# A change to a kernel

A Trainium2 kernel in raw Bass. Each change is traced through the code before it is run; then its result is given, and at the end why.

## The inputs

From the reference program:

~~~python
kernel_name = 'mk_decoder_preln_d1_seqx_r4_f2b62f'
~~~

The reference program's inputs, by name, type and shape:

~~~text
x: float32 [16, 128, 512]
ctx_2048: float32 [16, 128, 512]
mask_BxS2_ik0: int32 [16, 128]
L0_attn_time_maa_x: float32 [1, 1, 512]
L0_attn_time_maa_w: float32 [1, 1, 512]
L0_attn_time_maa_k: float32 [1, 1, 512]
L0_attn_time_maa_v: float32 [1, 1, 512]
L0_attn_time_maa_r: float32 [1, 1, 512]
L0_attn_time_maa_g: float32 [1, 1, 512]
L0_attn_time_maa_w1: float32 [512, 160]
L0_attn_time_maa_w2: float32 [5, 32, 512]
L0_attn_time_decay: float32 [1, 1, 512]
L0_attn_time_decay_w1: float32 [512, 64]
L0_attn_time_decay_w2: float32 [64, 512]
L0_attn_time_faaaa: float32 [8, 64]
L0_attn_W_r: float32 [512, 512]
L0_attn_W_k: float32 [512, 512]
L0_attn_W_v: float32 [512, 512]
L0_attn_W_g: float32 [512, 512]
L0_attn_W_o: float32 [512, 512]
L0_attn_ln_gamma: float32 [512]
L0_attn_ln_beta: float32 [512]
L0_xattn_Wq: float32 [512, 512]
L0_xattn_bq: float32 [512]
L0_xattn_Wk: float32 [512, 512]
L0_xattn_bk: float32 [512]
L0_xattn_Wv: float32 [512, 512]
L0_xattn_bv: float32 [512]
L0_xattn_Wo: float32 [512, 512]
L0_xattn_bo: float32 [512]
L0_xattn_ln_gamma: float32 [512]
L0_xattn_ln_beta: float32 [512]
L0_xattn_residual_scale: float32 []
L0_ffn_w1: float32 [2048, 512]
L0_ffn_b1: float32 [2048]
L0_ffn_w2: float32 [512, 2048]
L0_ffn_b2: float32 [512]
~~~

## The kernel

This version passes the check below. Parts that the changes do not touch are left out, as marked.

~~~python
from contextlib import ExitStack
import numpy as np
import concourse.bass as bass
from concourse import mybir
F32 = mybir.dt.float32
F32R = mybir.dt.float32r
BF16 = mybir.dt.bfloat16
I32 = mybir.dt.int32
I16 = mybir.dt.int16
ALU = mybir.AluOpType
ACT = mybir.ActivationFunctionType
AX_X = mybir.AxisListType.X
B, T, C = 16, 128, 512
P = 128
NC = C // P
# ... lines 16 to 21 stand in the diff
NF = FF // P
# ... lines 23 to 30 left out
def wide(ap, shape):
    return ap.to_broadcast(shape)
# ... lines 33 to 50 left out
def rwkv_phase(nc, a, x_out, persist):
    with ExitStack() as ctx:
        def sb(name, shape, dt=F32):
            return ctx.enter_context(nc.sbuf_tensor(name, shape, dt))
        semaphores = []
        def sem(name):
            semaphores.append(ctx.enter_context(nc.semaphore("r_" + name)))
# ... lines 58 to 68 stand in the diff
        gamma = sb("gamma", [P, NC])
        beta = sb("beta", [P, NC])
        vmean = sb("vmean", [P, NC * H])
        ident = sb("ident", [P, P])
# ... lines 73 to 75 left out
        xt = sb("xt", [P, 2, C])
# ... lines 77 to 83 stand in the diff
        stf = sb("stf", [P, 2, 6])
        mvf = sb("mvf", [P, 2, 2])
# ... lines 86 to 104 stand in the diff
        L = ctx.enter_context(nc.psum_tensor("L", [P, 2 * C], F32))
        wload = {n: sem(f"wload_{n}") for n in "krvgo"}
        wsplit_hi = sem("wsplit_hi")
        wsplit_lo = sem("wsplit_lo")
        cload = sem("cload")
        cload_late = sem("cload_late")
        setup = sem("setup")
        zeroed = sem("zeroed")
# ... lines 113 to 119 left out
        xnT_ready = sem("xnT_ready")
# ... lines 121 to 127 stand in the diff
        hi_ready = sem("hi_ready")
# ... lines 129 to 134 left out
        g_done, k_done, v_done, r_done = (sem(f"{n}_done") for n in "gkvr")
        g_tanh = sem("g_tanh")
        g_ready, k_ready, v_ready, r_ready = (sem(f"{n}_ready") for n in "gkvr")
        rk_ready = sem("rk_ready")
# ... lines 139 to 141 left out
        R_up = sem("R_up")
        K_up = sem("K_up")
        D_up = sem("D_up")
# ... lines 145 to 147 left out
        y_ready = sem("y_ready")
# ... lines 149 to 151 left out
        y_squared = sem("y_squared")
        y_sums = sem("y_sums")
# ... lines 154 to 157 left out
        z_gated = sem("z_gated")
        y_turned = sem("y_turned")
        zh_ready = sem("zh_ready")
        zl_ready = sem("zl_ready")
        o_done = sem("o_done")
        xr_in = sem("xr_in")
        x1_ready = sem("x1_ready")
        x1_out = sem("x1_out")
        wch_in = sem("wch_in")
        wch_used = sem("wch_used")
# ... lines 168 to 187 stand in the diff
            return t[:, :, :].rearrange("p k (b t) -> p (k b) t", b=2)
# ... lines 189 to 191 left out
        with nc.Block() as block:
            @block.sync
            def _(sp):
                sp.dma_start(xt[:, :, :], x_v[0]).then_inc(x_in, 16)
# ... lines 196 to 204 stand in the diff
                sp.dma_start(tdec[:, :], a["tdec"]).then_inc(cload_late, 16)
                sp.dma_start(masks[:, :, :], a["masks"]).then_inc(cload_late, 16)
# ... lines 207 to 235 stand in the diff
                for n in "kr":
                    pool.dma_start(chunks(stage[n]), weights_v[n]).then_inc(wload[n], 16)
                def up(r, i):
# ... lines 239 to 248 stand in the diff
                        for i in range(6):
# ... lines 250 to 252 left out
                        pool.tensor_tensor(PY[:, :, :].rearrange("p k t -> p (k t)").rearrange("p (g n) -> p g n", n=N),
                                           V[:, :, :].rearrange("p b (h n) -> p (b h) n", n=N),
# ... lines 255 to 267 stand in the diff
                pool.wait_ge(cload, 4 * 16)
                run(step)
            @block.scalar
            def _(act):
                def split_weight(n):
                    act.wait_ge(wload[n], 16)
# ... lines 274 to 283 stand in the diff
                    if p > 0:
                        act.wait_ge({"k": k_done, "v": v_done, "g": g_done, "r": r_done}[n], p)
# ... lines 286 to 289 left out
                def step(n, p, q, r):
# ... lines 291 to 297 left out
                    if f:
# ... lines 299 to 301 left out
                        else:
                            act.wait_ge(zeroed, 1)
                        act.activation(xn_now(), X1[:, :].rearrange("p (g t) -> p g t", t=T), ACT.Copy).then_inc(xnT_ready, 1)
# ... lines 305 to 345 stand in the diff
                            act.activation(D[:, 2 * T * k:2 * T * (k + 1)].rearrange("p (b t) -> p b t", b=2),
                                           X2[:, :].rearrange("p (b k t) -> p k b t", b=2, k=NC)[:, k, :, :], ACT.Exp,
# ... lines 348 to 359 left out
                    if t_:
                        act.wait_ge(z_gated, r + 1)
                        if s_:
                            act.wait_ge(r_done, q + 1)
                        elif r == PAIRS - 1:
# ... lines 365 to 371 stand in the diff
                            act.wait_ge(y_done, q)
                            act.wait_ge(bonus_v, q)
                        act.activation(V[:, :, :].rearrange("p b c -> p (b c)"), X0[:, :], ACT.Copy).then_inc(v_ready, 1)
                    if first:
# ... lines 376 to 382 stand in the diff
                            act.wait_ge(z_gated, q)
                        act.activation(S[:, :, :].rearrange("p k t -> p (k t)"), X0[:, :], ACT.Tanh, scale=0.5).then_inc(g_tanh, 1)
# ... lines 385 to 391 left out
            def _(pe):
# ... lines 393 to 405 stand in the diff
                    for k in range(NC):
# ... lines 407 to 416 left out
                    return mm
# ... lines 418 to 426 stand in the diff
                            pe.wait_ge(x1_ready, r)
                    elif i > 1 or r > 0:
                        pe.wait_ge(A_part, STEPS * r + i - 1)
                    ps = level_ps(i)
# ... lines 431 to 440 stand in the diff
                    if t_:
                        if r == 0:
# ... lines 443 to 449 stand in the diff
                                               start=True, stop=True)
                        mm.then_inc(bonus_done, 1)
                    if f:
                        pe.wait_ge(xn_ready, 2 * (p + 1))
# ... lines 454 to 460 stand in the diff
# ... lines 461 to 463 left out
                    if s_:
                        if q == 0:
                            pe.wait_ge(wsplit_lo, 1)
# ... lines 467 to 473 stand in the diff
                    if s_:
# ... lines 475 to 477 left out
                    if s_:
                        channel_major("k", X0, 2)
# ... lines 480 to 488 stand in the diff
                    if s_:
# ... lines 490 to 497 stand in the diff
# ... lines 498 to 510 left out
                    if t_:
                        level(r, 6)
                        pe.wait_ge(A_part, STEPS * (r + 1))
# ... lines 514 to 524 stand in the diff
# ... lines 525 to 536 left out
                        for k in range(NC):
                            for b in range(2):
                                rows = slice(D_DECAY * b, D_DECAY * b + D_DECAY)
# ... lines 540 to 542 left out
# ... lines 543 to 549 stand in the diff
                    if t_:
# ... lines 551 to 557 left out
                    if s_:
# ... lines 559 to 565 stand in the diff
                    if s_:
# ... lines 567 to 570 left out
                        for m in range(NC):
# ... lines 572 to 578 stand in the diff
                            pe.wait_ge(wsplit_lo, 5)
# ... lines 580 to 586 left out
            def _(dve):
# ... lines 588 to 609 left out
                def maa_x(p):
# ... lines 611 to 613 left out
# ... lines 614 to 620 stand in the diff
# ... lines 621 to 626 left out
                    else:
# ... lines 628 to 638 stand in the diff
                    dve.wait_ge(hi_ready, 4 * p + j)
                    xh, xl = half["wkvgr"[j]]
# ... lines 641 to 648 stand in the diff
# ... lines 649 to 651 left out
                    dve.wait_ge(level_done, STEPS * r + i + 1)
# ... lines 653 to 667 stand in the diff
                    accept(i)
                heads = [P, 2 * H, N]
                def by_head(t):
                    return t[:, :, :].rearrange("p b (h n) -> p (b h) n", n=N)
                def y_front(r):
# ... lines 673 to 683 stand in the diff
                    dve.wait_ge(y_rstd, r + 1)
                    dve.tensor_tensor(by_head(y), by_head(y), wide(sm[:, 2, :].unsqueeze(2), heads), ALU.mult).then_inc(y_scaled, 1)
# ... lines 686 to 692 stand in the diff
                    dve.tensor_reduce(vmean[:, :], per_head, AX_X, ALU.add).then_inc(v_sums, 1)
                    dve.wait_ge(v_sums, 1)
                    dve.tensor_scalar(vmean[:, :], vmean[:, :], 1.0 / N, None, ALU.mult).then_inc(v_means, 1)
# ... lines 696 to 702 stand in the diff
                    dve.tensor_scalar(gamma[:, :], gamma[:, :], 0.5, None, ALU.mult).then_inc(setup, 1)
                    dve.tensor_scalar(beta[:, :], beta[:, :], 0.5, None, ALU.mult).then_inc(setup, 1)
                def step(n, p, q, r):
                    first = p == 0
                    f, s_, t_ = p is not None, q is not None, r is not None
# ... lines 708 to 713 left out
                    if f:
                        maa_x(p)
                        if first:
# ... lines 717 to 728 stand in the diff
# ... lines 729 to 740 left out
                    if f:
                        mix(p, 2)
# ... lines 743 to 752 stand in the diff
# ... lines 753 to 767 left out
# ... lines 768 to 785 stand in the diff
    with ExitStack() as ctx:
        def sb(name, shape, dt=F32):
            return ctx.enter_context(nc.sbuf_tensor(name, shape, dt))
        semaphores = []
        def sem(name):
            semaphores.append(ctx.enter_context(nc.semaphore("c_" + name)))
            return semaphores[-1]
# ... lines 793 to 817 left out
        K = sb("Kx", [P, NC, 2 * T])
# ... lines 819 to 827 left out
        xr = sb("cxr", [P, 2, C])
        wch = sb("cwch", [P, FF])
# ... lines 830 to 832 left out
        S = ctx.enter_context(nc.psum_tensor("Sc", [P, 4, C], F32))
        wload = {n: sem(f"wload_{n}") for n in "qkvo"}
        wsplit_hi = sem("wsplit_hi")
        wsplit_lo = sem("wsplit_lo")
        cload = sem("cload")
        cload_late = sem("cload_late")
        setup = sem("setup")
        wsum_done = sem("wsum_done")
        x_in, ctx_in, xr_in, x2_out, wch_in = (sem(n) for n in ("x_in", "ctx_in", "xr_in", "x2_out", "wch_in"))
# ... lines 842 to 846 left out
        q_ready, k_ready = sem("q_ready"), sem("k_ready")
# ... lines 848 to 862 left out
        x_v = x_out.rearrange("(n b) t c -> n t b c", b=2)
        ctx_v = a["ctx"].rearrange("(n b) t c -> n t b c", b=2)
        weights_v = {n: a["X" + n].rearrange("(k p) c -> p k c", p=P) for n in "qkvo"}
        E_flat = E[:, :, :, :, :].rearrange("p b j k t -> p (b j k t)")
        stage = {"q": E_flat[:, 0:NC * C], "k": E_flat[:, NC * C:], "v": E_flat[:, 0:NC * C], "o": E_flat[:, NC * C:]}
# ... lines 868 to 870 left out
        def chunks(t):
            return t.rearrange("p (k c) -> p k c", k=NC)
# ... lines 873 to 1147 left out
                    dve.tensor_scalar(below[:, :], wch[:, :], persist["bounds"][:, bass.ds(p + PAIRS, 1)], None, ALU.is_lt).then_inc(below_ready, 1)
# ... lines 1149 to 1212 left out
                        dve.tensor_scalar(persist["bounds"][:, at:at + 4], wide(ws[:, w:w + 1], [P, 4]), 0.5 - side, None, ALU.mult).then_inc(setup, 1)
                run_pipeline(dve, step, PAIRS, 4)
        clear(nc, semaphores)
def ffn_phase(nc, a, x_out, persist):
    with ExitStack() as ctx:
        def sb(name, shape, dt=F32):
            return ctx.enter_context(nc.sbuf_tensor(name, shape, dt))
        def sem(name):
            return ctx.enter_context(nc.semaphore("f_" + name))
# ... lines 1222 to 1246 left out
        xr = [sb(f"fxr{n}", [P, C]) for n in range(2)]
# ... lines 1248 to 1256 left out
        cload, biases_in, b1_in, rows_in = (sem(n) for n in ("cload", "biases_in", "b1_in", "rows_in"))
        x_in = [sem(f"x_in{n}") for n in range(2)]
        xr_in = [sem(f"xr_in{n}") for n in range(2)]
        out_out = [sem(f"out_out{n}") for n in range(2)]
        s_ident, s_unit, s_zero, s_b1 = (sem(n) for n in ("ident", "unit", "zero", "b1"))
# ... lines 1262 to 1268 left out
        x_v = x_out
# ... lines 1270 to 1493 left out
def decoder_layer(nc, a, out):
# ... lines 1495 to 1501 stand in the diff
        ffn_phase(nc, a, out, persist)
def kernel(**inputs):
    import concourse.bacc as bacc
    from concourse.bass_utils import run_bass_kernel_spmd
    def attn(name):
        return np.asarray(inputs["L0_attn_" + name])
    def chunked(v):
        v = np.asarray(v).reshape(-1, NC, P)
        return np.ascontiguousarray(v.transpose(2, 0, 1))
# ... lines 1511 to 1515 left out
    w1, w2 = np.asarray(inputs["L0_ffn_w1"]), np.asarray(inputs["L0_ffn_w2"])
    arrays = {
# ... lines 1518 to 1521 left out
        "w1": attn("time_maa_w1"),
# ... lines 1523 to 1529 stand in the diff
        "wff": np.concatenate([w1.T.reshape(NC, P, FF),
# ... lines 1531 to 1553 left out
~~~

## The check

Each version is built for the chip and then run in the instruction-level simulator with its race detector on. The run must end, and the outputs must be finite and agree with the reference within bounds. A version can fail by a data race, a semaphore race, a deadlock, NaN or inf, wrong values, a read of memory that it has not written, or a refusal by the build. The simulator fills memory that was never written with NaN and refuses most reads of bytes that still belong to an earlier tile. The race detector takes semaphore waits and drains, with what follows from them, as order. Queue order serves between TensorE's matmuls and transposes, except in the row-tile case below; on another engine it does not order a compute instruction's write after an earlier compute instruction's read, whatever the distance. It also counts as data races, when nothing orders them, two engines on one PSUM bank and 32-partition quadrant, reads included; two matmuls from different row tiles of one tiling mode into one bank and quadrant; and two Pool instructions in which different Q7 cores both read or both write the same 16 partitions, the cores being counted from each operand's start partition. A wait on an engine's compute instruction covers its earlier compute instructions. Most reads of SBUF or PSUM bytes last written under another tensor's name are refused, padding included.

## Change 1, to the kernel above

~~~diff
--- before.py
+++ after.py
@@ -16,6 +16,7 @@
 PAIRS = B // 2
 H, N = 8, 64
 D_MIX, D_DECAY = 32, 64
+MIX_ROWS = 3 * D_MIX + 2
 LEVELS = [1, 2, 4, 8, 16, 32, 64]
 XH, XD = 16, 32
 FF = 2048
@@ -58,11 +59,10 @@
             return semaphores[-1]
         W = {n: (sb(f"W{n}h", [P, NC, C], F32R), sb(f"W{n}l", [P, NC, C], F32R)) for n in "rkvgo"}
         w1 = sb("w1", [P, NC, 5 * D_MIX])
-        w2a = sb("w2a", [4 * D_MIX, C])
-        w2b = sb("w2b", [D_MIX, C])
+        w2s = sb("w2s", [MIX_ROWS, 5, C], F32R)
         wd1 = sb("wd1", [P, NC, D_DECAY])
         wd2 = sb("wd2", [2 * D_DECAY, C])
-        maa = sb("maa", [P, 6, NC])
+        maa = sb("maa", [P, NC])
         tdec = sb("tdec", [P, NC])
         usel = sb("usel", [P, NC, 2])
         bonus = sb("bonus", [P, NC])
@@ -77,7 +77,9 @@
         xnT = sb("xnT", [P, NC, 2, T + 1])
         xx = sb("xx", [P, NC, 2 * T])
         a4 = sb("a4", [P, 2 * T])
-        a1 = sb("a1", [D_MIX, 2 * T])
+        ah = sb("ah", [P, 2 * T], F32R)
+        al = sb("al", [P, 2 * T], F32R)
+        stack = sb("stack", [MIX_ROWS, 5, 2 * T], F32R)
         aw = [sb(f"aw{s}", [2 * D_DECAY, T]) for s in range(2)]
         xf = [sb(f"xf{s}", [P, NC, 2 * T]) for s in range(2)]
         half = {n: (sb(f"x{n}h", [P, NC, 2 * T], F32R), sb(f"x{n}l", [P, NC, 2 * T], F32R)) for n in "kvgr"}
@@ -86,19 +88,16 @@
         vef = sb("vef", [P, 2])
         rsf = sb("rsf", [P, 2])
         S = sb("S", [P, NC, 2 * T])
-        z = sb("z", [P, NC, 2 * T])
-        R = sb("R", [P, 2 * NC, T])
-        K = [sb(f"K{s}", [P, NC * 2 * T]) for s in range(2)]
+        R = sb("R", [P, 2 * NC, 2, T])
+        K = sb("K", [P, 2, NC * 2 * T])
         V = sb("V", [P, 2, C])
-        D = sb("D", [P, 2 * NC * 2 * T])
+        D = sb("D", [P, 3 * NC * T])
         PY = sb("PY", [P, NC, 2 * T])
         dg = sb("dg", [P, 2 * H])
-        A = sb("A", [P, 2, 2, NC, T])
+        A = sb("A", [P, 2, NC, 2, T])
         y = sb("y", [P, 2, C])
-        ysq = sb("ysq", [P, 2, C])
         sm = sb("sm", [P, 3, 2 * H])
-        xr = sb("xr", [P, 2, C])
-        wch = sb("wch", [P, FF // 2])
+        wch = sb("wch", [P, FF // 4])
         X0 = ctx.enter_context(nc.psum_tensor("X0", [P, 2 * C], F32))
         X1 = ctx.enter_context(nc.psum_tensor("X1", [P, 2 * C], F32))
         X2 = ctx.enter_context(nc.psum_tensor("X2", [P, 2 * C], F32))
@@ -121,7 +120,15 @@
         xx_ready = sem("xx_ready")
         xxx_ready = sem("xxx_ready")
         a_done = sem("a_done")
-        a_ready = sem("a_ready")
+        a_tanh = sem("a_tanh")
+        a_hi = sem("a_hi")
+        a_lo = sem("a_lo")
+        stacked = sem("stacked")
+        g_stacked = sem("g_stacked")
+        w2_in = sem("w2_in")
+        w2_hi, w2_lo = sem("w2_hi"), sem("w2_lo")
+        w2_stacked = sem("w2_stacked")
+        ones_ready = sem("ones_ready")
         m_done = sem("m_done")
         mix_ready = sem("mix_ready")
         xf_ready = sem("xf_ready")
@@ -168,20 +175,29 @@
         x_v = a["x"].rearrange("(n b) t c -> n t b c", b=2)
         o_v = x_out.rearrange("(n b) t c -> n t b c", b=2)
         weights_v = {n: a["W" + n].rearrange("(k p) c -> p k c", p=P) for n in "kgvro"}
-        A_flat = A[:, :, :, :, :].rearrange("p a b k t -> p (a b k t)")
-        stage = {"k": A_flat, "r": D[:, :], "v": A_flat, "g": D[:, :], "o": A_flat}
+        A_flat = A[:, :, :, :, :].rearrange("p b k a t -> p (b k a t)")
+        K_flat = K[:, :, :].rearrange("p s n -> p (s n)")
+        ysq = PY[:, :, :].rearrange("p k t -> p (k t)").rearrange("p (b c) -> p b c", b=2)
+        z = y[:, :, :].rearrange("p b c -> p (b c)").rearrange("p (k t) -> p k t", k=NC)
+        w2_pieces = ((PY[:, :, :].rearrange("p k t -> p (k t)"), half["v"][0], half["r"][0], 0, 2),
+                     (y[:, :, :].rearrange("p b c -> p (b c)"), half["v"][1], half["r"][1], 2, 4),
+                     (S[:, :, :].rearrange("p k t -> p (k t)"), half["g"][0], half["g"][1], 4, 5))
+        stage = {"k": A_flat, "r": K_flat, "v": A_flat, "g": K_flat, "o": A_flat}
         split_order = "krvgo"
         STEPS = len(LEVELS)
         def chunks(t):
             return t.rearrange("p (k c) -> p k c", k=NC)
-        D_at = [sum(2 * NC * T >> j for j in range(i)) for i in range(STEPS)]
+        def D_all(i):
+            at = 2 * NC * T * (i % 2)
+            return D[:, at:at + (2 * NC * T >> i)]
         def level_D(i, side):
-            n = 2 * NC * T >> i
-            return D[:, D_at[i]:D_at[i] + n].rearrange("p (n two) -> p n two", two=2)[:, :, side]
+            return D_all(i).rearrange("p (n two) -> p n two", two=2)[:, :, side]
+        def R_head(par):
+            return R[N * par:N * par + N, :, par, :]
         def tokens(t, i, side):
             return t.rearrange("p (n two m) -> p n two m", two=2, m=LEVELS[i])[:, :, side, :]
         def level_ps(i):
-            return (L, X2)[i % 2][:, :].rearrange("p (a b k t) -> p a b k t", a=2, b=2, k=NC)
+            return (L, X2)[i % 2][:, :].rearrange("p (b k a t) -> p b k a t", a=2, b=2, k=NC)
         def xn_now():
             return xnT[:, :, :, 1:T + 1].rearrange("p k b t -> p (k b) t")
         def eights(t):
@@ -196,9 +212,12 @@
                 sp.dma_start(ident[:, :], a["ident"]).then_inc(cload, 16)
                 sp.dma_start(mhalf[:, :], a["mhalf"]).then_inc(cload, 16)
                 sp.dma_start(w1[:, :, :], a["w1"].rearrange("(k p) f -> p k f", p=P)).then_inc(cload, 16)
-                sp.dma_start(maa[:, :, :], a["maa"]).then_inc(cload, 16)
-                sp.dma_start(w2a[:, :], a["w2"][0:4 * D_MIX, :]).then_inc(cload_late, 16)
-                sp.dma_start(w2b[:, :], a["w2"][4 * D_MIX:5 * D_MIX, :]).then_inc(cload_late, 16)
+                sp.dma_start(maa[:, :], a["maa"]).then_inc(cload, 16)
+                for raw, _, _, j0, j1 in w2_pieces:
+                    piece = raw[0:D_MIX, 0:C * (j1 - j0)].rearrange("d (j c) -> d j c", c=C)
+                    sp.dma_start(piece, a["w2"].rearrange("(j d) c -> d j c", d=D_MIX)[:, j0:j1, :]).then_inc(w2_in, 16)
+                    sp.dma_start(raw[D_MIX:D_MIX + 1, 0:C * (j1 - j0)].rearrange("d (j c) -> d j c", c=C),
+                                 a["maar"].rearrange("(d j) c -> d j c", d=1)[:, j0:j1, :]).then_inc(w2_in, 16)
                 sp.dma_start(wd1[:, :, :], a["wd1"].rearrange("(k p) f -> p k f", p=P)).then_inc(cload_late, 16)
                 sp.dma_start(wd2[0:D_DECAY, :], a["wd2"]).then_inc(cload_late, 16)
                 sp.dma_start(wd2[D_DECAY:2 * D_DECAY, :], a["wd2"]).then_inc(cload_late, 16)
@@ -207,29 +226,32 @@
                 sp.dma_start(gamma[:, :], a["gamma"]).then_inc(cload_late, 16)
                 sp.dma_start(beta[:, :], a["beta"]).then_inc(cload_late, 16)
                 sp.dma_start(bonus[:, :], a["u"]).then_inc(cload_late, 16)
+                def load_part(p, part):
+                    if p > 0 or part > 0:
+                        sp.wait_ge(wch_used, 4 * p + part)
+                    sp.dma_start(wch[:, :], a["wff"][p, :, FF // 4 * part:FF // 4 * (part + 1)]).then_inc(wch_in, 16)
                 def step(n, p, q, r):
-                    if r is not None:
-                        if r > 0:
-                            sp.wait_ge(x1_ready, r)
-                            sp.dma_start(o_v[r - 1], xr[:, :, :]).then_inc(x1_out, 16)
-                            sp.wait_ge(x1_out, 16 * r)
-                        sp.dma_start(xr[:, :, :], x_v[r]).then_inc(xr_in, 16)
+                    if r is not None and r > 0:
+                        sp.wait_ge(x1_ready, r)
+                        sp.dma_start(o_v[r - 1], y[:, :, :]).then_inc(x1_out, 16)
                     if n is not None and n > 0:
                         sp.wait_ge(xn_turned, n)
                         sp.dma_start(xt[:, :, :], x_v[n]).then_inc(x_in, 16)
+                    if p == 0:
+                        for i, w in enumerate("vgo"):
+                            sp.wait_ge(wsplit_lo, i + 1)
+                            sp.dma_start(chunks(stage[w]), weights_v[w]).then_inc(wload[w], 16)
                     if p is not None:
-                        if p > 0:
-                            sp.wait_ge(wch_used, 2 * p)
-                        sp.dma_start(wch[:, :], a["wff"][p, :, 0:FF // 2]).then_inc(wch_in, 16)
-                        if p == 0:
-                            for i, w in enumerate("vgo"):
-                                sp.wait_ge(wsplit_lo, i + 1)
-                                sp.dma_start(chunks(stage[w]), weights_v[w]).then_inc(wload[w], 16)
-                        sp.wait_ge(wch_used, 2 * p + 1)
-                        sp.dma_start(wch[:, :], a["wff"][p, :, FF // 2:]).then_inc(wch_in, 16)
+                        for part in range(3):
+                            load_part(p, part)
+                    if r is not None:
+                        sp.wait_ge(zl_ready, r + 1)
+                        sp.dma_start(y[:, :, :], x_v[r]).then_inc(xr_in, 16)
+                    if p is not None:
+                        load_part(p, 3)
                 run(step)
                 sp.wait_ge(x1_ready, PAIRS)
-                sp.dma_start(o_v[PAIRS - 1], xr[:, :, :]).then_inc(x1_out, 16)
+                sp.dma_start(o_v[PAIRS - 1], y[:, :, :]).then_inc(x1_out, 16)
                 sp.wait_ge(x1_out, 16 * PAIRS)
             @block.gpsimd
             def _(pool):
@@ -239,10 +261,11 @@
                     pool.wait_ge(level_done, STEPS * r + i + 1)
                     if i == 0:
                         pool.wait_ge(decay_ready, r + 1)
+                        pool.wait_ge(rk_ready, r + 1)
                     else:
                         pool.wait_ge(D_up, 5 * r + i)
                         pool.wait_ge(K_up, 6 * r + i)
-                    left = tokens(K[r % 2][:, :], i, 0)
+                    left = tokens(K[:, r % 2, :], i, 0)
                     pool.tensor_tensor(left, left, wide(level_D(i, 1).unsqueeze(2), left.shape), ALU.mult).then_inc(K_up, 1)
                 def step(n, p, q, r):
                     if r is not None:
@@ -255,13 +278,16 @@
                                            wide(dg[:, :].unsqueeze(2), [P, 2 * H, N]), ALU.mult).then_inc(bonus_v, 1)
                         pool.wait_ge(y_var, r + 1)
                         pool.tensor_tensor(sm[:, 2, :], sm[:, 1, :], mhalf[:, 0:2 * H], ALU.pow).then_inc(y_rstd, 1)
-                    if q is not None:
-                        pool.wait_ge(k_ready, q + 1)
-                        pool.wait_ge(r_ready, q + 1)
-                        if q > 0:
-                            pool.wait_ge(y_ready, q)
-                        pool.tensor_tensor(PY[:, :, :].rearrange("p k t -> p (k t)"), R[:, :, :].rearrange("p g t -> p (g t)"),
-                                           K[q % 2][:, :], ALU.mult).then_inc(rk_ready, 1)
+                    if p == 0:
+                        pool.wait_ge(w2_hi, 3)
+                        pool.wait_ge(w2_lo, 3)
+                        for _, high, low, j0, j1 in w2_pieces:
+                            for at, src in ((0, high), (D_MIX, high), (2 * D_MIX, low)):
+                                pool.dma_start(w2s[at:at + D_MIX, j0:j1, :].rearrange("d j c -> d (j c)"),
+                                             src[0:D_MIX, :, :].rearrange("d k t -> d (k t)")[:, 0:C * (j1 - j0)]).then_inc(w2_stacked, 16)
+                            for at, src in ((3 * D_MIX, high), (3 * D_MIX + 1, low)):
+                                pool.dma_start(w2s[at:at + 1, j0:j1, :].rearrange("d j c -> d (j c)"),
+                                             src[D_MIX:D_MIX + 1, :, :].rearrange("d k t -> d (k t)")[:, 0:C * (j1 - j0)]).then_inc(w2_stacked, 16)
                     if n is not None:
                         pool.wait_ge(var_eps, n + 1)
                         pool.tensor_tensor(rsf[:, :], vef[:, :], mhalf[:, 0:2], ALU.pow).then_inc(rstd, 1)
@@ -274,10 +300,33 @@
                     if n == "v":
                         act.wait_ge(v_centered, 1)
                     act.activation(W[n][0][:, :, :], chunks(stage[n]), ACT.Copy).then_inc(wsplit_hi, 1)
-                def abs_sum(p, half_chunk):
-                    act.wait_ge(wch_in, 32 * p + 16 * (half_chunk + 1))
-                    act.activation(wch[:, :], wch[:, :], ACT.Abs,
-                                   accum_out=persist["abs_sum"][:, p * 2 + half_chunk:p * 2 + half_chunk + 1]).then_inc(wch_used, 1)
+                def abs_sum(p, part):
+                    act.wait_ge(wch_in, 64 * p + 16 * (part + 1))
+                    at = 4 * p + part
+                    act.activation(wch[:, :], wch[:, :], ACT.Abs, accum_out=persist["abs_sum"][:, at:at + 1]).then_inc(wch_used, 1)
+                def stack_rows(j, at, src):
+                    act.activation(stack[at:at + D_MIX, j, :], src[D_MIX * j:D_MIX * j + D_MIX, :], ACT.Copy).then_inc(stacked, 1)
+                def stack_inputs(p):
+                    act.wait_ge(a_done, p + 1)
+                    if p > 0:
+                        act.wait_ge(m_done, 5 * p)
+                        act.wait_ge(g_stacked, 3 * p)
+                    act.activation(a4[:, :], X1[:, 0:2 * T], ACT.Tanh).then_inc(a_tanh, 1)
+                    act.wait_ge(a_tanh, 2 * p + 1)
+                    act.activation(ah[:, :], a4[:, :], ACT.Copy).then_inc(a_hi, 1)
+                    stack_rows(0, 0, a4)
+                    stack_rows(0, 2 * D_MIX, a4)
+                    act.wait_ge(a_lo, p + 1)
+                    stack_rows(0, D_MIX, al.bitcast(F32))
+                    for j in range(1, 4):
+                        stack_rows(j, 0, a4)
+                        stack_rows(j, 2 * D_MIX, a4)
+                        stack_rows(j, D_MIX, al.bitcast(F32))
+                    act.wait_ge(stacked, 12 * (p + 1))
+                    act.activation(a4[0:D_MIX, :], X1[0:D_MIX, C:C + 2 * T], ACT.Tanh).then_inc(a_tanh, 1)
+                    act.wait_ge(a_tanh, 2 * (p + 1))
+                    for at in (0, 2 * D_MIX):
+                        act.activation(stack[at:at + D_MIX, 4, :], a4[0:D_MIX, :], ACT.Copy).then_inc(g_stacked, 1)
                 def hi(p, j):
                     n = "wkvgr"[j]
                     act.wait_ge(xf_ready, 5 * p + j + 1)
@@ -305,41 +354,45 @@
                         if first:
                             split_weight("k")
                             split_weight("r")
+                            for i, (raw, high, _, j0, j1) in enumerate(w2_pieces):
+                                act.wait_ge(w2_in, 6 * 16)
+                                act.activation(high[0:D_MIX + 1, :, :].rearrange("d k t -> d (k t)")[:, 0:C * (j1 - j0)],
+                                               raw[0:D_MIX + 1, 0:C * (j1 - j0)], ACT.Copy).then_inc(w2_hi, 1)
                     if s_:
                         act.wait_ge(k_done, q + 1)
-                        if q > 1:
+                        if q == 0:
+                            act.wait_ge(wsplit_lo, 4)
+                        elif q > 1:
                             act.wait_ge(level_done, STEPS * (q - 1))
-                            act.wait_ge(rk_ready, q - 1)
-                        act.activation(K[q % 2][:, :], X0[:, :], ACT.Copy).then_inc(k_ready, 1)
-                    if f:
-                        act.wait_ge(a_done, p + 1)
-                        if p > 0:
-                            act.wait_ge(m_done, 5 * p)
-                        act.activation(a4[:, :], X1[:, 0:2 * T], ACT.Tanh).then_inc(a_ready, 1)
-                        act.activation(a1[:, :], X1[0:D_MIX, C:C + 2 * T], ACT.Tanh).then_inc(a_ready, 1)
+                        act.activation(K[:, q % 2, :], X0[:, :], ACT.Copy).then_inc(k_ready, 1)
+                    if f:
+                        stack_inputs(p)
                         act.wait_ge(wd1_done, p + 1)
                         if p > 1:
                             act.wait_ge(wd2_done, p - 1)
                         act.activation(aw[p % 2][:, :], X1[:, 0:T], ACT.Tanh).then_inc(aw_ready, 1)
                         hi(p, 1)
                         abs_sum(p, 0)
+                        abs_sum(p, 1)
                     if t_:
                         act.wait_ge(y_ready, r + 1)
-                        act.activation(ysq[:, :, :], y[:, :, :], ACT.Square).then_inc(y_squared, 1)
+                        act.activation(ysq, y[:, :, :], ACT.Square).then_inc(y_squared, 1)
                     if first:
                         split_weight("v")
                     if s_:
                         act.wait_ge(r_done, q + 1)
                         if q > 0:
                             act.wait_ge(level_done, STEPS * q)
-                            act.wait_ge(rk_ready, q)
-                        act.activation(R[:, :, :].rearrange("p g t -> p (g t)"), X1[:, :], ACT.Copy).then_inc(r_ready, 1)
+                        else:
+                            act.wait_ge(zeroed, 2)
+                        for par in range(2):
+                            act.activation(R_head(par), X1[N * par:N * par + N, :].rearrange("p (g t) -> p g t", t=T), ACT.Copy).then_inc(r_ready, 1)
                         act.wait_ge(wd2_done, q + 1)
                         if q == 0:
                             act.wait_ge(wsplit_lo, 4)
-                            act.wait_ge(cload_late, 10 * 16)
+                            act.wait_ge(cload_late, 8 * 16)
                         else:
-                            act.wait_ge(R_up, 6 * q)
+                            act.wait_ge(R_up, 12 * q)
                             act.wait_ge(K_up, 6 * q)
                             act.wait_ge(D_up, 5 * q)
                         for k in range(NC):
@@ -365,7 +418,7 @@
                             act.wait_ge(r_done, PAIRS)
                         if r > 0:
                             act.wait_ge(o_done, r)
-                        act.activation(half["r"][0][:, :, :], z[:, :, :], ACT.Copy).then_inc(zh_ready, 1)
+                        act.activation(half["r"][0][:, :, :], z, ACT.Copy).then_inc(zh_ready, 1)
                     if s_:
                         act.wait_ge(v_done, q + 1)
                         if q > 0:
@@ -376,7 +429,8 @@
                         split_weight("g")
                     if f:
                         hi(p, 2)
-                        abs_sum(p, 1)
+                        abs_sum(p, 2)
+                        abs_sum(p, 3)
                     if s_:
                         act.wait_ge(g_done, q + 1)
                         if q > 0:
@@ -393,13 +447,18 @@
                 def turn(out, in_):
                     return pe.transpose(out, in_, ident[:, :])
                 def mix(p, j, ps):
+                    if j == 0:
+                        if p == 0:
+                            pe.wait_ge(w2_stacked, 15 * 16)
+                            pe.wait_ge(ones_ready, 1)
+                        pe.wait_ge(stacked, 12 * p + 3)
+                    elif j == 1:
+                        pe.wait_ge(stacked, 12 * (p + 1))
+                    elif j == 3:
+                        pe.wait_ge(g_stacked, 3 * (p + 1))
+                    at = (0, 1, 2, 4, 3)[j]
                     for k in range(NC):
-                        if j == 3:
-                            w, x = w2b[:, P * k:P * k + P], a1[:, :]
-                        else:
-                            at = D_MIX * min(j, 3)
-                            w, x = w2a[at:at + D_MIX, P * k:P * k + P], a4[at:at + D_MIX, :]
-                        mm = pe.matmul(ps[:, 2 * T * k:2 * T * (k + 1)], w, x, start=True, stop=True)
+                        mm = pe.matmul(ps[:, 2 * T * k:2 * T * (k + 1)], w2s[:, at, P * k:P * k + P], stack[:, at, :], start=True, stop=True)
                     mm.then_inc(m_done, 1)
                 def channel_major(n, ps, m):
                     xh, xl = half[n]
@@ -418,9 +477,9 @@
                 def level(r, i):
                     if i == 0:
                         pe.wait_ge(k_ready, r + 1)
-                        pe.wait_ge(r_ready, r + 1)
+                        pe.wait_ge(r_ready, 2 * (r + 1))
                     else:
-                        pe.wait_ge(R_up, 6 * r + i)
+                        pe.wait_ge(R_up, 12 * r + 2 * i)
                         pe.wait_ge(K_up, 6 * r + i)
                     if i == 1:
                         if r > 0:
@@ -431,10 +490,8 @@
                     for b in range(2):
                         for k in range(NC):
                             g = 2 * k + b
-                            for par in range(2):
-                                rows = slice(N * par, N * par + N)
-                                mm = pe.matmul(ps[:, par, b, k, :], K[r % 2][rows, T * g:T * g + T], tokens(R[rows, g, :], i, 1),
-                                               start=True, stop=True)
+                            mm = pe.matmul(ps[:, b, k, :, :].rearrange("p a t -> p (a t)"), K[:, r % 2, T * g:T * g + T],
+                                           tokens(R[:, g, :, :].rearrange("p a t -> p (a t)"), i, 1), start=True, stop=True)
                     mm.then_inc(level_done, 1)
                 def step(n, p, q, r):
                     f, s_, t_ = p is not None, q is not None, r is not None
@@ -443,7 +500,7 @@
                             pe.wait_ge(setup, 5)
                         pe.wait_ge(rk_ready, r + 1)
                         if r + 1 < PAIRS:
-                            pe.wait_ge(mix_ready, 5 * NC * (r + 2))
+                            pe.wait_ge(mix_ready, 5 * (r + 2))
                         for b in range(2):
                             for k in range(NC):
                                 mm = pe.matmul(X1[:, H * b + 2 * k:H * b + 2 * k + 2], PY[:, k, T * b:T * b + T], usel[:, k, :],
@@ -454,7 +511,7 @@
                         if t_:
                             pe.wait_ge(bonus_ready, r + 1)
                         elif p > 0:
-                            pe.wait_ge(mix_ready, 5 * NC * p)
+                            pe.wait_ge(mix_ready, 5 * p)
                         for k in range(NC):
                             for b in range(2):
                                 mm = turn(X1[:, (2 * k + b) * T:(2 * k + b + 1) * T], xt[:, b, P * k:P * k + P])
@@ -467,7 +524,7 @@
                         else:
                             pe.wait_ge(g_ready, q)
                         pe.wait_ge(lo_ready, 4 * q + 1)
-                        pe.wait_ge(mix_ready, 5 * NC * q + 3 * NC)
+                        pe.wait_ge(mix_ready, 5 * q + 3)
                         channel_major("k", X0, 0)
                     if t_:
                         level(r, 1)
@@ -480,9 +537,10 @@
                     if f:
                         pe.wait_ge(xxx_ready, NC * (p + 1))
                         pe.wait_ge(xnT_ready, p + 1)
-                        for out, c0, c1 in ((X1[:, 0:2 * T], 0, 4 * D_MIX), (X1[0:D_MIX, C:C + 2 * T], 4 * D_MIX, 5 * D_MIX)):
-                            for k in range(NC):
-                                mm = pe.matmul(out, w1[:, k, c0:c1], xf[0][:, k, :], start=k == 0, stop=k == NC - 1)
+                        for k in range(NC):
+                            pe.matmul(X1[:, 0:2 * T], w1[:, k, 0:4 * D_MIX], xf[0][:, k, :], start=k == 0, stop=k == NC - 1)
+                        for k in range(NC):
+                            mm = pe.matmul(X1[0:D_MIX, C:C + 2 * T], w1[:, k, 4 * D_MIX:5 * D_MIX], xf[0][:, k, :], start=k == 0, stop=k == NC - 1)
                         mm.then_inc(a_done, 1)
                     if t_:
                         level(r, 3)
@@ -490,8 +548,8 @@
                         channel_major("k", X0, 3).then_inc(k_done, 1)
                     if f:
                         if p == 0:
-                            pe.wait_ge(cload_late, 10 * 16)
-                        pe.wait_ge(a_ready, 2 * (p + 1))
+                            pe.wait_ge(cload_late, 8 * 16)
+                        pe.wait_ge(a_tanh, 2 * (p + 1))
                         mix(p, 0, X1)
                     if t_:
                         level(r, 4)
@@ -514,11 +572,11 @@
                         pe.wait_ge(v_ready, r + 1)
                         for b in range(2):
                             for h in range(H):
-                                mm = pe.matmul(X2[:, C * b + N * h:C * b + N * h + N], A[:, h % 2, b, h // 2, :],
+                                mm = pe.matmul(X2[:, C * b + N * h:C * b + N * h + N], A[:, b, h // 2, h % 2, :],
                                                V[:, b, N * h:N * h + N], start=True, stop=True)
                         mm.then_inc(y_done, 1)
                     if f:
-                        pe.wait_ge(mix_ready, 5 * NC * p + 2 * NC)
+                        pe.wait_ge(mix_ready, 5 * p + 2)
                         mix(p, 2, X0)
                     if s_:
                         pe.wait_ge(lo_ready, 4 * (q + 1))
@@ -543,7 +601,7 @@
                         if q == 0:
                             pe.wait_ge(wsplit_lo, 3)
                         if f:
-                            pe.wait_ge(mix_ready, 5 * NC * p + 3 * NC)
+                            pe.wait_ge(mix_ready, 5 * p + 3)
                         else:
                             pe.wait_ge(k_ready, q + 1)
                         token_major("v", half["v"], X0, 0)
@@ -559,7 +617,8 @@
                         token_major("v", half["v"], X0, 1).then_inc(v_done, 1)
                     if f:
                         if s_:
-                            pe.wait_ge(r_ready, q + 1)
+                            pe.wait_ge(r_ready, 2 * (q + 1))
+                            pe.wait_ge(rk_ready, q + 1)
                         else:
                             pe.wait_ge(aw_ready, p + 1)
                         mix(p, 3, X1)
@@ -572,7 +631,7 @@
                             mm = channel_major("g", X0, m)
                         mm.then_inc(g_done, 1)
                     if f:
-                        pe.wait_ge(mix_ready, 5 * NC * p + 4 * NC)
+                        pe.wait_ge(mix_ready, 5 * p + 4)
                         mix(p, 4, X1)
                     if t_:
                         if r == 0:
@@ -614,7 +673,7 @@
                     for k in range(NC):
                         dve.scalar_tensor_tensor(
                             xf[0][:, k, :].rearrange("p (b t) -> p b t", b=2), xx[:, k, :].rearrange("p (b t) -> p b t", b=2),
-                            maa[:, 0, k:k + 1], xnT[:, k, :, 1:T + 1], ALU.mult, ALU.add).then_inc(xxx_ready, 1)
+                            maa[:, k:k + 1], xnT[:, k, :, 1:T + 1], ALU.mult, ALU.add).then_inc(xxx_ready, 1)
                 def mix(p, j):
                     dve.wait_ge(m_done, 5 * p + j + 1)
                     if j == 0:
@@ -628,11 +687,10 @@
                         dve.wait_ge(hi_ready, 4 * p + j - 2)
                         dve.wait_ge(lo_ready, 4 * p + j - 2)
                     ps = (X1, X0, X0, X1, X1)[j]
-                    for k in range(NC):
-                        dve.scalar_tensor_tensor(xf[(j + 1) % 2][:, k, :], ps[:, 2 * T * k:2 * T * (k + 1)], maa[:, j + 1, k:k + 1],
-                                                 xx[:, k, :], ALU.add, ALU.mult).then_inc(mix_ready, 1)
+                    dve.tensor_tensor(xf[(j + 1) % 2][:, :, :].rearrange("p k t -> p (k t)"), ps[:, :],
+                                      xx[:, :, :].rearrange("p k t -> p (k t)"), ALU.mult).then_inc(mix_ready, 1)
                 def xf_sum(p, j):
-                    dve.wait_ge(mix_ready, 5 * NC * p + NC * (j + 1))
+                    dve.wait_ge(mix_ready, 5 * p + j + 1)
                     out = xf[(j + 1) % 2]
                     dve.tensor_tensor(eights(out), eights(out), xn_now(), ALU.add).then_inc(xf_ready, 1)
                 def lo(p, j):
@@ -641,8 +699,8 @@
                     dve.tensor_tensor(xl[:, :, :], xf[(j + 1) % 2][:, :, :], xh[:, :, :].bitcast(F32), ALU.subtract).then_inc(lo_ready, 1)
                 def accept(i):
                     m = LEVELS[i]
-                    out = A[:, :, :, :, :].rearrange("p a b k (n two m) -> p (a b k) n two m", two=2, m=m)[:, :, :, 1, :]
-                    got = level_ps(i).rearrange("p a b k (n m) -> p (a b k) n m", m=m)
+                    out = A[:, :, :, :, :].rearrange("p b k a (n two m) -> p (b k a) n two m", two=2, m=m)[:, :, :, 1, :]
+                    got = level_ps(i).rearrange("p b k a (n m) -> p (b k a) n m", m=m)
                     mask = wide(masks[:, i, :].rearrange("p (n m) -> p n m", m=m).unsqueeze(1), [P, 4 * NC, HALF // m, m])
                     dve.copy_predicated(out, mask, got).then_inc(A_part, 1)
                 def level(r, i):
@@ -653,15 +711,15 @@
                     if i < 6:
                         if i == 0:
                             dve.wait_ge(decay_ready, r + 1)
-                            dve.wait_ge(rk_ready, r + 1)
                         else:
-                            dve.wait_ge(R_up, 6 * r + i)
+                            dve.wait_ge(R_up, 12 * r + 2 * i)
                             dve.wait_ge(D_up, 5 * r + i)
-                        right = tokens(R[:, :, :].rearrange("p g t -> p (g t)"), i, 1)
-                        dve.tensor_tensor(right, right, wide(level_D(i, 0).unsqueeze(2), right.shape), ALU.mult).then_inc(R_up, 1)
+                        for par in range(2):
+                            right = R_head(par).rearrange("p g (n two m) -> p g n two m", two=2, m=LEVELS[i])[:, :, :, 1, :]
+                            decay = level_D(i, 0)[N * par:N * par + N, :].rearrange("p (g n) -> p g n", g=2 * NC)
+                            dve.tensor_tensor(right, right, wide(decay.unsqueeze(3), right.shape), ALU.mult).then_inc(R_up, 1)
                         if i < 5:
-                            n = 2 * NC * T >> (i + 1)
-                            dve.tensor_tensor(D[:, D_at[i + 1]:D_at[i + 1] + n], level_D(i, 0), level_D(i, 1), ALU.mult).then_inc(D_up, 1)
+                            dve.tensor_tensor(D_all(i + 1), level_D(i, 0), level_D(i, 1), ALU.mult).then_inc(D_up, 1)
                     if i > 0:
                         dve.wait_ge(A_part, STEPS * r + i)
                     absorb(i)
@@ -673,11 +731,24 @@
                     dve.wait_ge(y_done, r + 1)
                     dve.wait_ge(bonus_v, r + 1)
                     if r > 0:
-                        dve.wait_ge(y_turned, r)
+                        dve.wait_ge(x1_out, 16 * r)
                     dve.tensor_tensor(y[:, :, :].rearrange("p b c -> p (b c)"), X2[:, :], PY[:, :, :].rearrange("p k t -> p (k t)"), ALU.add).then_inc(y_ready, 1)
+                def rk(q):
+                    dve.wait_ge(r_done, q + 1)
+                    dve.wait_ge(k_ready, q + 1)
+                    dve.tensor_tensor(PY[:, :, :].rearrange("p k t -> p (k t)"), X1[:, :], K[:, q % 2, :], ALU.mult).then_inc(rk_ready, 1)
+                def lower_stack(p):
+                    dve.wait_ge(a_hi, p + 1)
+                    if p > 0:
+                        dve.wait_ge(stacked, 12 * p)
+                    dve.tensor_tensor(al[:, :], a4[:, :], ah[:, :].bitcast(F32), ALU.subtract).then_inc(a_lo, 1)
+                def lower_g(p):
+                    dve.wait_ge(g_stacked, 3 * p + 2)
+                    dve.tensor_tensor(stack[D_MIX:2 * D_MIX, 4, :], a4[0:D_MIX, :], stack[0:D_MIX, 4, :].bitcast(F32),
+                                      ALU.subtract).then_inc(g_stacked, 1)
                 def y_stats(r):
                     dve.wait_ge(y_squared, r + 1)
-                    dve.tensor_reduce(sm[:, 0, :], by_head(ysq), AX_X, ALU.add).then_inc(y_sums, 1)
+                    dve.tensor_reduce(sm[:, 0, :], ysq.rearrange("p b (h n) -> p (b h) n", n=N), AX_X, ALU.add).then_inc(y_sums, 1)
                     dve.wait_ge(y_sums, r + 1)
                     dve.tensor_scalar(sm[:, 1, :], sm[:, 0, :], 1.0 / N, EPS_WKV, ALU.mult, ALU.add).then_inc(y_var, 1)
                 def y_scale(r):
@@ -686,7 +757,7 @@
                 def z_gate(r):
                     dve.wait_ge(z_affine, NC * (r + 1))
                     dve.wait_ge(g_ready, r + 1)
-                    dve.tensor_tensor(z[:, :, :], z[:, :, :], S[:, :, :], ALU.mult).then_inc(z_gated, 1)
+                    dve.tensor_tensor(z, z, S[:, :, :], ALU.mult).then_inc(z_gated, 1)
                 def center_v():
                     per_head = stage["v"].rearrange("p (g n) -> p g n", n=N)
                     dve.wait_ge(wload["v"], 16)
@@ -696,7 +767,7 @@
                     dve.wait_ge(v_means, 1)
                     dve.tensor_tensor(per_head, per_head, wide(vmean[:, :].unsqueeze(2), [P, NC * H, N]), ALU.subtract).then_inc(v_centered, 1)
                 def prepare():
-                    dve.wait_ge(cload_late, 10 * 16)
+                    dve.wait_ge(cload_late, 8 * 16)
                     dve.wait_ge(setup, 1)
                     for par in range(2):
                         dve.tensor_copy(usel[N * par:N * par + N, :, par], bonus[N * par:N * par + N, :]).then_inc(setup, 1)
@@ -717,12 +788,22 @@
                             split_weight("k")
                             split_weight("r")
                             prepare()
+                            for raw, high, low, j0, j1 in w2_pieces:
+                                dve.wait_ge(w2_hi, 3)
+                                cut = slice(0, C * (j1 - j0))
+                                dve.tensor_tensor(low[0:D_MIX + 1, :, :].rearrange("d k t -> d (k t)")[:, cut], raw[0:D_MIX + 1, cut],
+                                                  high[0:D_MIX + 1, :, :].rearrange("d k t -> d (k t)")[:, cut].bitcast(F32),
+                                                  ALU.subtract).then_inc(w2_lo, 1)
                     if t_:
                         level(r, 2)
+                    if f:
+                        lower_stack(p)
+                    if t_:
                         level(r, 3)
                     if f:
                         mix(p, 0)
                         xf_sum(p, 0)
+                        lower_g(p)
                     if t_:
                         level(r, 4)
                     if f:
@@ -743,10 +824,13 @@
                         xf_sum(p, 2)
                     if t_:
                         y_stats(r)
+                    if s_:
+                        rk(q)
+                    if t_:
                         y_scale(r)
                         z_gate(r)
                         dve.wait_ge(zh_ready, r + 1)
-                        dve.tensor_tensor(half["r"][1][:, :, :], z[:, :, :], half["r"][0][:, :, :].bitcast(F32), ALU.subtract).then_inc(zl_ready, 1)
+                        dve.tensor_tensor(half["r"][1][:, :, :], z, half["r"][0][:, :, :].bitcast(F32), ALU.subtract).then_inc(zl_ready, 1)
                     if f:
                         mix(p, 3)
                         if first:
@@ -768,18 +852,21 @@
                     if t_:
                         dve.wait_ge(o_done, r + 1)
                         dve.wait_ge(xr_in, 16 * (r + 1))
-                        flat = xr[:, :, :].rearrange("p b c -> p (b c)")
+                        flat = y[:, :, :].rearrange("p b c -> p (b c)")
                         dve.tensor_tensor(flat, flat, X2[:, :], ALU.add).then_inc(x1_ready, 1)
                     if f:
                         if first:
                             split_weight("o")
                             dve.wait_ge(wsplit_lo, 5)
                             dve.memset(A_flat, 0.0).then_inc(zeroed, 1)
-                            dve.wait_ge(zeroed, 2)
+                            dve.wait_ge(zeroed, 3)
                         lo(p, 4)
                 dve.memset(usel[:, :, :], 0.0).then_inc(setup, 1)
                 dve.memset(xnT[:, :, :, :], 0.0).then_inc(zeroed, 1)
+                dve.memset(R[:, :, :, :], 0.0).then_inc(zeroed, 1)
                 dve.wait_ge(cload, 4 * 16)
+                dve.tensor_scalar(stack[3 * D_MIX:MIX_ROWS, :, :].rearrange("d j t -> d (j t)"),
+                                  wide(ident[3 * D_MIX:MIX_ROWS, 0:1], [2, 5 * 2 * T]), 0.0, 1.0, ALU.mult, ALU.add).then_inc(ones_ready, 1)
                 run(step)
         clear(nc, semaphores)
 def cross_phase(nc, a, x_out, persist):
@@ -1495,7 +1582,7 @@
     with ExitStack() as ctx:
         def sb(name, shape, dt=F32):
             return ctx.enter_context(nc.sbuf_tensor(name, shape, dt))
-        persist = {"abs_sum": sb("abs_sum", [P, 2 * PAIRS]), "bounds": sb("bounds", [P, 2 * PAIRS]), "wscale": sb("wscale", [P, 2])}
+        persist = {"abs_sum": sb("abs_sum", [P, 4 * PAIRS]), "bounds": sb("bounds", [P, 2 * PAIRS]), "wscale": sb("wscale", [P, 2])}
         rwkv_phase(nc, a, out, persist)
         persist["wq"] = sb("wq", [P, PAIRS, FF], BF16)
         cross_phase(nc, a, out, persist)
@@ -1523,7 +1610,8 @@
         "w2": attn("time_maa_w2").reshape(5 * D_MIX, C),
         "wd1": attn("time_decay_w1"),
         "wd2": attn("time_decay_w2"),
-        "maa": chunked(np.concatenate([attn("time_maa_" + n).reshape(1, C) for n in "xwkvrg"])),
+        "maa": chunked(attn("time_maa_x"))[:, 0],
+        "maar": np.concatenate([attn("time_maa_" + n).reshape(1, C) for n in "wkvrg"]),
         "tdec": chunked(attn("time_decay"))[:, 0],
         "u": attn("time_faaaa").reshape(NC, 2, N).transpose(1, 2, 0).reshape(P, NC),
         "gamma": chunked(attn("ln_gamma"))[:, 0], "beta": chunked(attn("ln_beta"))[:, 0],
~~~

### Trace

1. The diff, in order.
- Constants and buffers: `MIX_ROWS` = 98. `w2s`, `stack`, `ah`, `al` are new. `a1`, `z`, `ysq`, `xr`, `w2a`, `w2b` go. `D`, `wch` and `maa` shrink, `R` doubles, and `K` and `A` are re-laid.
- Semaphores: `a_tanh`, `a_hi`, `a_lo`, `stacked`, `g_stacked`, `w2_in`, `w2_hi`, `w2_lo`, `w2_stacked`, `ones_ready`.
- Aliases: `ysq` on PY, `z` on y, `w2_pieces` on PY, y, S and `half`; stages "r" and "g" on K.
- SP: six w2/maar loads; `wch` in four parts; residual and output through y; the v, g, o weight loads move.
- Pool: waits `rk_ready`, issues 15 stacking DMAs, loses the r*k product.
- ACT: `abs_sum` in quarters, `stack_inputs`, w2 high parts, R in two head halves.
- PE: mix from 98 rows; level matmuls over full K=128 with zero-padded R; new counts.
- DVE: mix becomes one `tensor_tensor`; `rk`, `lower_stack`, `lower_g`, w2 low parts; memset of R; ones rows.
- Persist and host arrays: `abs_sum` is 4*PAIRS wide; `maar` added.

2. Space. Per partition, added: w2s 5*512*4 = 10 KiB, stack 5*256*4 = 5 KiB, ah and al 1 KiB each, R 4 KiB, so 21 KiB. Removed: z, ysq, xr 12 KiB; wch 2; D 8 to 6, so 2; w2a and w2b 4; a1 1; so 21 KiB. Growth is about nil.

3. Does D in 1536 floats hold all levels? `D_all(0)` is 0..1024, `D_all(1)` 1024..1536, `D_all(2)` 0..256, `D_all(5)` 1024..1056. Level 2 overwrites level 0, so level 0's readers matter. `D_up` for level 2 follows level 1 on DVE, after `level_done` and the wait on `D_up`. Pool read level 0 for `K_up` 6r+1. PE level 1 waits `K_up` 6r+1, and DVE level 1 waits `level_done` for i=1, so Pool's read is ordered.

4. Mix algebra. w2s rows are 0-31 high, 32-63 high, 64-95 low, 96 maa high, 97 maa low. Stack rows are 0 hi, 32 lo, 64 hi, 96-97 one. The product gives hi*hi + lo*hi + hi*lo + maa. The index `(0, 1, 2, 4, 3)[j]` maps g to 4 and r to 3, matching the "wkvrg" order of `maar`. The old code took `maa[:, j + 1]`, pairing g with r's vector; whether those vectors differ is not in the printed lines. The new pairing is the consistent one.

5. w2 staging. There are 6 loads, and ACT waits `6 * 16`. Three high writes and three low writes meet `w2_hi` 3 and `w2_lo` 3. The Pool DMAs count 5 per piece, 15 in all, and PE waits `15 * 16`. The destination is F32R; the Trainium skill's DMA page says a float32r destination always casts and that casts belong to GpSimd, which is the issuer here. Could `hi(0, 2)` overwrite `half["v"]` during these copies? It waits `xf_ready` 3, which needs DVE mix, which needs PE mix(0, 0), which waits `w2_stacked`. Ordered.

6. Stack reuse. For p=1, ACT waits `m_done` 5 and `g_stacked` 3, so PE's reads of stack and DVE's read of a4 are over. `lower_g` waits 3p+2, reached only by two ACT increments, then adds the third itself; PE waits 3(p+1). `al` is rewritten by DVE after `stacked` 12p, covering ACT's reads. No count is ambiguous. Operands start at 0, 32, 64 or 96, and `lower_g`'s two inputs share quadrant 0.

7. y as residual. SP stores y after `x1_ready` r; `y_front` waits `x1_out` 16r before rewriting it. The reload waits `zl_ready` r+1, which follows the `zh_ready` wait, so both z reads are done. Closed.

8. SP against ACT at p = 0. SP now runs, in this order:
`if p == 0: for i, w in enumerate("vgo"): sp.wait_ge(wsplit_lo, i + 1)` with each weight load, then `for part in range(3): load_part(p, part)`.
By hand: wait `wsplit_lo` 1 (k), load v; wait 2 (r), load g; wait 3, load o; only then load_part(0, 0), which raises `wch_in` to 16. Before the change the first wch load stood ahead of these waits.

9. What produces `wsplit_lo` 3? `split_order` is "krvgo", so the third low split is v. The low half is the stage minus `W[n][0]`, and `W["v"][0]` is written by ACT's `split_weight("v")`. DVE's wait inside its own `split_weight` is among left-out lines, but the data dependence demands the ACT half. On ACT, step p=0 reads: split k, split r, w2 highs, `stack_inputs(p)`, aw, `hi(p, 1)`, `abs_sum(p, 0)`, `abs_sum(p, 1)`, and after that `if first: split_weight("v")`.

10. Does `abs_sum(0, 0)` get its data? It does `act.wait_ge(wch_in, 64 * p + 16 * (part + 1))`, which is 16. The only increments of `wch_in` in this phase are in SP's `load_part`. So ACT waits for `wch_in` 16, SP waits for `wsplit_lo` 3, DVE's v split waits for ACT's v split, and ACT's v split stands behind the abs_sum wait. The cycle closes.

11. Could anything break it? Another third increment of `wsplit_lo` could only be g or o, which follow v on DVE and whose loads need SP. Stage v itself is loaded (needs only `wsplit_lo` 1), and `center_v` needs only that load, so v is ready but ACT never reaches it. Even without this, `abs_sum(0, 1)` needs a second load behind the same SP wait. Nothing on the queues reorders a blocked wait.

12. Earlier refusals: `al.bitcast(F32)` is called on the tensor rather than on a sliced access pattern. Whether the tensor has it is not shown, so it stays a small risk for the build.

13. Weighing. The ring SP → DVE → ACT → SP is met on every schedule in the first p=0 step, before any output. No race or wrong value found precedes it. The forecast is a hang with SP at `wsplit_lo` >= 3 and ACT at `wch_in` >= 16.

Verdict before the run: it deadlocks (chance of passing: 4 in 100).

### Result

The version deadlocked.

~~~text
DeadlockException: Deadlock detected!
simulate(): machine quiescent with 20 timeline(s) still parked — deadlock:
  core 0 I-1236: parked on SemWait { wait: SyncWait { sync_type: semaphore, id: 133, ant_name: Some("r_mix_ready"), wait_mode: sem_ge_imm, wait_value: Some(4), wait_reg: None }, receive_overhead_ns: 29 }
  core 0 I-212: parked on SemWait { wait: SyncWait { sync_type: semaphore, id: 114, ant_name: Some("r_var_eps"), wait_mode: sem_ge_imm, wait_value: Some(2), wait_reg: None }, receive_overhead_ns: 35 }
  core 0 I-4326: parked on SemWait { wait: SyncWait { sync_type: semaphore, id: 105, ant_name: Some("r_wsplit_hi"), wait_mode: sem_ge_imm, wait_value: Some(3), wait_reg: None }, receive_overhead_ns: 7 }
[cut]
~~~

## Trying a fix

Step 10 closes this ring. `r_wsplit_hi` 3 is likely DVE's wait for the v high half in left-out `split_weight`; `r_mix_ready` 4 is PE before `mix(0, 4, X1)`, behind DVE. `r_var_eps` 2 is Pool's later victim. The remaining parked timelines are cut.

~~~diff
--- before.py
+++ after.py
@@ -238,11 +238,11 @@
                         sp.wait_ge(xn_turned, n)
                         sp.dma_start(xt[:, :, :], x_v[n]).then_inc(x_in, 16)
-                    if p == 0:
-                        for i, w in enumerate("vgo"):
-                            sp.wait_ge(wsplit_lo, i + 1)
-                            sp.dma_start(chunks(stage[w]), weights_v[w]).then_inc(wload[w], 16)
                     if p is not None:
                         for part in range(3):
                             load_part(p, part)
+                            if p == 0:
+                                w = "vgo"[part]
+                                sp.wait_ge(wsplit_lo, part + 1)
+                                sp.dma_start(chunks(stage[w]), weights_v[w]).then_inc(wload[w], 16)
                     if r is not None:
                         sp.wait_ge(zl_ready, r + 1)
@@ -735,5 +735,5 @@
                     dve.tensor_tensor(y[:, :, :].rearrange("p b c -> p (b c)"), X2[:, :], PY[:, :, :].rearrange("p k t -> p (k t)"), ALU.add).then_inc(y_ready, 1)
                 def rk(q):
-                    dve.wait_ge(r_done, q + 1)
+                    dve.wait_ge(r_ready, 2 * (q + 1))
                     dve.wait_ge(k_ready, q + 1)
                     dve.tensor_tensor(PY[:, :, :].rearrange("p k t -> p (k t)"), X1[:, :], K[:, q % 2, :], ALU.mult).then_inc(rk_ready, 1)
~~~

Parts 0 and 1 now precede the wait for `wsplit_lo` 3, so ACT passes both sums and splits v. Part 2 needs only `wch_used` 2. A hidden fault is mended as well: `rk` and ACT's `R_head` copies both read X1 after `r_done`, unordered on the same banks; waiting for both `r_ready` increments orders them. ACT needs nothing after `rk` to get there. Left-out lines, such as the `abs_sum` reader, remain the risk. Chance of passing: 77 in 100.

The patched version passed the check.

The run confirms that the program ends without the ring; the patched version was not run on a chip. The patch cures the fault by putting each of the first three `wch` parts ahead of one weight load; part 3 stays where it was. The g load gives up its early issue: it now stands behind `load_part(0, 1)`, which waits for `wch_used` 1. The `rk` hunk was not tested alone, so the forecast's hidden fault is unproven by a run. ACT's copies waiting for `rk_ready` could be another place; that was not run, and it rests on left-out DVE lines ahead of `rk`. The `split_weight` wait was a guess, marked likely.

## Why change 1 failed

The rule comes from the code: each engine's block is executed in order, so a blocked wait holds everything behind it. Before the change, SP's first `wch` load stood ahead of the weight waits. A chip would hang too, since the waits cannot be met there either.

For `rk`, the check counts two engines reading one PSUM bank and quadrant unordered as a race. Earlier, Pool multiplied from R in SBUF after `r_ready`.

The trace in hindsight. The forecast was right, for the right cause. Steps 8 to 10 decided it by setting SP's new order against ACT's, and they hold. Step 9 inferred the wait inside DVE's left-out `split_weight`, and the parked `r_wsplit_hi` >= 3 bears it out. The doubt in step 12 about `al.bitcast(F32)` is settled, since the program was built and simulated.

Step 13 found no race ahead of the hang, and that stands, but the trace missed a later hazard in the failing version. `rk` reads X1 after `r_done`, and ACT's two copies into `R_head(par)` read the same X1 banks after the same semaphore, with no order between the engines in the printed lines. The PSUM page of the Trainium skill counts reads against reads as a collision. The hang comes before it, and no run showed it; the patched version orders the two reads.

To carry over. When instructions on one queue change order with its waits, list for each such wait the instruction that satisfies it and what stands ahead of that instruction on its own engine, and follow the waits found there in the same way. Here a `wch` load had been placed behind a wait whose producer needed an ACT instruction that sat behind that load's consumer.
